# A change to a kernel

A Trainium2 kernel in raw Bass. Each change is traced through the code before it is run; then its result is given, and at the end why.

## The inputs

From the reference program:

~~~python
kernel_name = 'mk_sandwich_d1_jaxref_r8_6a6fe5'
~~~

The reference program's inputs, by name, type and shape:

~~~text
L0_attn_x: float32 [4, 512, 128]
L0_attn_w_qkv: float32 [384, 128]
L0_attn_w_out: float32 [128, 128]
L0_ffn_router_w: float32 [128, 8]
L0_ffn_w1: float32 [8, 128, 128]
L0_ffn_w2: float32 [8, 128, 128]
L0_ffn_shared_gate_up: float32 [128, 256]
L0_ffn_shared_down: float32 [128, 128]
L0_ffn_shared_gate_w: float32 [128, 1]
~~~

## The kernel

This version passes the check below. Parts that the changes do not touch are left out, as marked.

~~~python
import math
from contextlib import ExitStack
import concourse.bass as bass
from concourse import mybir
F32 = mybir.dt.float32
F32R = mybir.dt.float32r
U32 = mybir.dt.uint32
ACT = mybir.ActivationFunctionType
ALU = mybir.AluOpType
AX = mybir.AxisListType
P = 128
B, T, D = 4, 512, 128
NT = T // P
H, HD = 16, 8
G = 4
HG = H // G
KEYS = 64
KB = NT * KEYS
SNAKE = 23
E = 8
RC = E + 2
VW = 32
QSCALE = float(HD) ** -0.5
EPS = 1e-5
MROW = 96
C_ID, C_SEL = 0, P
C_HM = C_SEL + G * 8 * 32
C_ONE = C_HM + HG
C_VM = C_ONE + G * HG
C_VB = C_VM + 2
C_IO = C_VB + VW
C_END = C_IO + E
def snake_parts():
    rows = T // SNAKE
    return rows - rows % 2, rows * SNAKE
def hidden_bank(n):
    return 4 + n % 2 if n < E + 2 else (2, 4, 3)[(n - E - 2) % 3]
def output_bank(m):
    return (3, 0)[m % 2] if m < E + 1 else 5 + (m - E - 1) % 3
def scalar_k(k):
    return k in (-1, 1, 3, 5)
def weighted(m, tiles=NT):
    b, k = m // (E + 1), m % (E + 1) - 1
    mine = [j for j in range(-1, E) if scalar_k(j) == scalar_k(k)]
    return "yb" if scalar_k(k) else "ya", NT * (len(mine) * b + mine.index(k)) + tiles
def sh_count(n):
    b, k = divmod(n, E + 2)
    return (E + 1) * (b - 1) + (1 if k <= 1 else k)
def program(nc, x, w_qkv, w_out, router_w, w1, w2, gate_up, down, gate_w, consts, out):
    rows, tail = snake_parts()
    with ExitStack() as ctx:
        def sb(name, shape, dt=F32):
            return ctx.enter_context(nc.sbuf_tensor(name, shape, dt))
        def sem(name):
            return ctx.enter_context(nc.semaphore(name))
        cst = sb("cst", [P, C_END])
        sel = sb("sel", [P, G, 8, 32], F32R)
        X = sb("X", [P, B, NT, D])
        XN = sb("XN", [P, 2, NT, D])
# ... lines 60 to 72 left out
        Qs = sb("Qs", [P, 2, G, T], F32R)
# ... lines 74 to 82 left out
        Y = sb("Y", [P, NT, D])
        O = sb("O", [P, 2, NT, D])
        oT = sb("oT", [P, T])
        TR = sb("TR", [P, B, NT, D])
        X3 = sb("X3", [P, NT, D])
        XH = sb("XH", [P, B, T], F32R)
        XL = sb("XL", [P, B, T], F32R)
        w1n = sb("w1n", [P, E, D])
        w1h = sb("w1h", [P, E, D], F32R)
# ... lines 92 to 105 left out
        FO = XN
        LG = sb("LG", [P, B, NT, RC])
        DL = sb("DL", [P, B, NT, E + 1])
        EX = sb("EX", [P, B, NT, E + 1])
        EZ = sb("EZ", [P, B, NT])
        PB = sb("PB", [P, B, NT, E])
        M8 = sb("M8", [P, B, NT, 8])
        I8 = sb("I8", [P, B, NT, 8], U32)
        EQ = sb("EQ", [P, B, 2, NT, E])
        CW = sb("CW", [P, B, NT, E])
        nmx = sb("nmx", [P, B, 3, NT])
        SG = sb("SG", [P, B, NT])
        mh = sb("mh", [P, B, NT])
        ST = sb("ST", [P, 4, B, NT, 6])
        MV = sb("MV", [P, 4, B, NT, 2])
        VE = sb("VE", [P, 4, B, NT])
        RS = sb("RS", [P, 4, B, NT])
        NM = sb("NM", [P, 4, B, NT])
        nhalf = sb("nhalf", [P, NT])
        warm = sb("warm", [P, 1])
        base = sb("base", [P, NT, E + 1])
        ps = [ctx.enter_context(nc.psum_tensor(f"bank{i}", [P, 512], F32)) for i in range(8)]
        S1, S2 = ps[0:2], ps[2:4]
        PA, PBk = ps[4], ps[5]
        PC, PD = ps[6], ps[7]
        names = ("ld_cst ld_wqkv ld_wout ld_w1 ld_w2 ld_gu ld_dwn ld_rw "
                 "selr kones vones mzero nhalf_set base_set wT woT_ps wTh wTl woTr "
                 "w1hs w1ls guhs guls rwhs rwls rwz "
                 "xn xT_ps xh xl qc xk qh ql kc kh kl v_ps vb qs_ps qs ks_ps ks kb_d kb_p "
                 "s1 mx mq mT_ps mev s2 ex pv avc at rd on oT_ps oTs y tr x3n x3T_ps x3h x3l rt lg "
                 "nx dl ez sm rs8 pb m8 i8 eq eqs cw z1 sg "
                 "yc h th_s sh0 sh hp ys ya yb pa fa f1 f2 mh_s step").split()
        S = {n: sem(n) for n in names}
        ld_x = [sem(f"ld_x{b}") for b in range(B)]
        st, ag, ve, pw, nm = ([sem(f"{n}{k}") for k in range(4)] for n in ("st", "ag", "ve", "pw", "nm"))
        stored = [sem(f"stored{b}") for b in range(B)]
        ld_id, kdma = sem("ld_id"), sem("kdma")
        ident = cst[:, C_ID:C_ID + P]
        x_v = x.rearrange("b (t p) d -> b p t d", p=P)
        out_v = out.rearrange("b (t p) d -> b p t d", p=P)
        def bank(t, n, w=P):
            return t[:, 0:n * w].rearrange("p (n w) -> p n w", n=n)
        def y_bank(b):
            return PA if b + 1 < B - 1 else S1[0]
        def x3_bank(b):
            return PA if b + 2 < B - 1 else S1[1]
        def s2_bank(n):
            return n % 2 if n < 8 * (B - 1) else 0
        def snake(src, dst):
            s = src[:, 0:rows * SNAKE].rearrange("p (r two c) -> p r two c", two=2, c=SNAKE)
            d = dst[:, 0:rows * SNAKE].rearrange("p (r two c) -> p r two c", two=2, c=SNAKE)
            return [(s[:, :, 0], d[:, :, 0]), (s[:, :, 1, ::-1], d[:, :, 1]), (src[:, tail:T], dst[:, tail:T])]
        def wait_weighted(engine, m):
            name, value = weighted(m)
            engine.wait_ge(S[name], value)
        block = ctx.enter_context(nc.Block())
        @block.sync
        def _(sp):
# ... lines 164 to 171 left out
            sp.dma_start(gun[:], gate_up.rearrange("d (c f) -> d c f", c=2)).then_inc(S["ld_gu"], 16)
            sp.dma_start(w1n[:], w1.rearrange("e d f -> d e f")).then_inc(S["ld_w1"], 16)
            sp.dma_start(w2n[:], w2.rearrange("e f d -> f e d")).then_inc(S["ld_w2"], 16)
            sp.dma_start(dwn[:], down).then_inc(S["ld_dwn"], 16)
            sp.wait_ge(S["kones"], 1)
            for u in range(2):
                for s in range(NT):
                    sp.dma_start(Kb[MROW:P, u, :, s].bitcast(F32), kone[MROW:P].bitcast(F32)).then_inc(kdma, 16)
            for b in range(B):
                sp.wait_ge(S["f2"], NT * (b + 1))
# ... lines 182 to 185 left out
        def _(pool):
# ... lines 187 to 191 left out
            def w_low(lo, full, hi, hs_, n, signal):
                pool.wait_ge(hs_, n)
                nc.gpsimd.tensor_tensor(lo, full, hi.bitcast(F32), ALU.subtract).then_inc(signal, 1)
            def k_blocks(b):
                pool.wait_ge(S["ld_cst"], 16)
                pool.wait_ge(S["ks"], 2 * b + 2)
                if b >= 2:
                    pool.wait_ge(S["s2"], 8 * (b - 1))
                shape = [MROW, NT, HG, KEYS]
                for g in (2, 3):
                    rows_ = Ks[0:MROW, g].bitcast(F32).rearrange("p (s k) -> p s k", s=NT)
                    nc.gpsimd.tensor_tensor(
                        Kb[0:MROW, b % 2, g], rows_.unsqueeze(2).to_broadcast(shape),
                        cst[0:MROW, C_HM:C_HM + HG].unsqueeze(1).unsqueeze(3).to_broadcast(shape),
                        ALU.mult).then_inc(S["kb_p"], 1)
            def key_columns(b):
                if b >= 1:
                    pool.wait_ge(S["v_ps"], b)
                for to, src, done in ((xkh, xTh, "xh"), (xkl, xTl, "xl")):
                    pool.wait_ge(S[done], 3 * (b + 1))
                    nc.gpsimd.tensor_copy(
                        to[:].rearrange("p s (two k) -> p s two k", two=2),
                        src[:, 0:T:2].rearrange("p (s k) -> p s k", s=NT).unsqueeze(2)
                        .to_broadcast([P, NT, 2, KEYS])).then_inc(S["xk"], 1)
            def router_exp(b):
                pool.wait_ge(S["base_set"], 2)
                pool.wait_ge(S["dl"], 2 * (b + 1))
                nc.gpsimd.tensor_tensor(EX[:, b], base[:], DL[:, b], ALU.pow).then_inc(S["ez"], 2)
            def powers(k, b, n=1):
                pool.wait_ge(ve[k], b + n)
                if k == 0 and b == 0:
                    pool.wait_ge(S["nhalf_set"], 1)
                for c in range(b, b + n):
                    nc.gpsimd.tensor_tensor(RS[:, k, c], VE[:, k, c], nhalf[:], ALU.pow).then_inc(pw[k], 1)
# ... lines 226 to 235 left out
            def add_weighted(b):
                for j in (1, 2):
                    pool.wait_ge(S["yb"], weighted((E + 1) * b + 2 * j + 2)[1])
                    if j == 2:
                        pool.wait_ge(S["pa"], 2 * b + 1)
                    nc.gpsimd.tensor_tensor(Tm[:, 0], Tm[:, 0], Tm[:, j], ALU.add).then_inc(S["pa"], 1)
# ... lines 242 to 263 left out
        def _(pe):
            mm, tp = nc.tensor.matmul, nc.tensor.transpose
            def weights_T():
                pe.wait_ge(ld_id, 16)
                pe.wait_ge(S["ld_wqkv"], 16)
                for c in range(3):
                    i = tp(PC[:, c * P:(c + 1) * P], wqkv_n[:, c], ident)
                i.then_inc(S["wT"], 1)
                pe.wait_ge(S["ld_wout"], 16)
                tp(PD[:, 0:P], wout_n[:], ident).then_inc(S["woT_ps"], 1)
            def x_T(b):
                if b >= 1:
                    pe.wait_ge(S["qs"], G * b - 1)
                if b >= 3:
                    pe.wait_ge(S["yc"], b - 2)
                for t in range(NT):
                    pe.wait_ge(S["xn"], NT * b + t + 1)
                    i = tp(PA[:, t * P:(t + 1) * P], XN[:, b % 2, t], ident)
                i.then_inc(S["xT_ps"], 1)
            def split3(out_, wh, wl, vh, vl):
                mm(out_, wh, vh, start=True, stop=False)
                mm(out_, wl, vh, start=False, stop=False)
                return mm(out_, wh, vl, start=False, stop=True)
            def qkv(b):
                pe.wait_ge(S["xh"], 3 * (b + 1))
                pe.wait_ge(S["xl"], 3 * (b + 1))
                if b == 0:
                    pe.wait_ge(S["wTh"], 1)
                    pe.wait_ge(S["wTl"], 1)
                else:
                    pe.wait_ge(S["vb"], NT * b)
                split3(PBk[:], wqkvh[:, 0], wqkvl[:, 0], xTh[:], xTl[:]).then_inc(S["qc"], 1)
                split3(PA[:, 0:KB], wqkvh[:, 1], wqkvl[:, 1], xTh[:, 0:T:2], xTl[:, 0:T:2]).then_inc(S["kc"], 1)
            def select_k(b):
                if b == 0:
                    pe.wait_ge(S["selr"], 1)
                pe.wait_ge(S["kh"], b + 1)
                pe.wait_ge(S["kl"], b + 1)
                for half in range(2):
                    if half == 1:
                        pe.wait_ge(S["qh"], b + 1)
                        pe.wait_ge(S["ql"], b + 1)
                    for g in (0, 1):
                        o = (PA, PBk)[half][0:MROW, g * KB:(g + 1) * KB]
                        mm(o, sel[:, 2 * half + g, 4:7], kch[:], start=True, stop=False)
                        i = mm(o, sel[:, 2 * half + g, 5:8], kcl[:], start=False, stop=True)
                    i.then_inc(S["ks_ps"], 1)
            def select_q(b, g):
                if g < 2:
                    pe.wait_ge(S["ks"], 2 * b + g + 1)
                else:
                    pe.wait_ge(S["qs"], G * b + g - 1)
                o = (PA, PBk)[g % 2][0:MROW, :]
                mm(o, sel[:, g, 0:3], qch[:], start=True, stop=False)
                mm(o, sel[:, g, 2:5], qcl[:], start=False, stop=True).then_inc(S["qs_ps"], 1)
            def values(b):
                pe.wait_ge(S["qs"], G * b + G)
                pe.wait_ge(S["xk"], 2 * b + 2)
                for s in range(NT):
                    o = PBk[:, s * P:(s + 1) * P]
                    mm(o, xkh[:, s], wqkvh[:, 2], start=True, stop=False)
                    mm(o, xkh[:, s], wqkvl[:, 2], start=False, stop=False)
                    i = mm(o, xkl[:, s], wqkvh[:, 2], start=False, stop=True)
                i.then_inc(S["v_ps"], 1)
            def scores_q(b, s):
                for half in range(2):
                    n = (b * NT + s) * 2 + half
                    if half == 0:
                        pe.wait_ge(S["qs"], G * (b + 1))
                        pe.wait_ge(S["kb_d"], HG * (b + 1))
                    else:
                        pe.wait_ge(S["kb_p"], 2 * (b + 1))
                    if n >= 2:
                        pe.wait_ge(S["mx"], n - 1)
                    for j in range(2):
                        g = 2 * half + j
                        i = mm(S1[n % 2][:, j * 256:(j + 1) * 256], Qs[0:MROW, b % 2, g, s * P:(s + 1) * P],
                               Kb[0:MROW, b % 2, g, s], start=True, stop=True)
                    i.then_inc(S["s1"], 1)
            def max_T(b):
                pe.wait_ge(S["mq"], 2 * (b + 1))
                if b >= 1:
                    pe.wait_ge(S["avc"], NT * b)
                for s in range(NT):
                    i = tp(PC[:, s * P:(s + 1) * P], Mq[:, b % 2, s].bitcast(F32), ident)
                i.then_inc(S["mT_ps"], 1)
            def scores_k(b, s, halves=(0, 1)):
                for half in halves:
                    n = (b * NT + s) * 2 + half
                    pe.wait_ge(S["mev"], 2 * b + half + 1)
                    if b == 0 and s == 0 and half == 0:
                        pe.wait_ge(kdma, 16 * 2 * NT)
                    if n >= 2:
                        pe.wait_ge(S["ex"], n if b == B - 1 else n - 1)
                    for j in range(4):
                        g, pr = 2 * half + j // 2, j % 2
                        i = mm(S2[s2_bank(n)][:, j * P:(j + 1) * P],
                               Kb[:, b % 2, g, s, 2 * pr:2 * pr + 2],
                               Qs[:, b % 2, g, s * P:(s + 1) * P], start=True, stop=True)
                    i.then_inc(S["s2"], 1)
            def attend(b, s):
                if s == 0:
                    pe.wait_ge(S["mev"], 2 * b + 2)
                if NT * b + s >= 1:
                    pe.wait_ge(S["avc"], NT * b + s)
                pe.wait_ge(S["vb"], NT * (b + 1))
                pe.wait_ge(S["vones"], 2)
                for half in range(2):
                    n = (b * NT + s) * 2 + half
                    pe.wait_ge(S["ex"], n + 1)
                    for j in range(4):
                        i = mm(PC[j * VW:(j + 1) * VW, (s % 2) * 2 * P + half * P:(s % 2) * 2 * P + (half + 1) * P],
                               Vb[:, b % 2, s, half * 4 + j], Pr[:, n % 4, j], start=True, stop=True)
                i.then_inc(S["pv"], 1)
            def attend_T(b, s):
                pe.wait_ge(S["avc"], NT * b + s + 1)
                if s == 0 and b >= 1:
                    pe.wait_ge(S["oTs"], b)
                if s == 2:
                    pe.wait_ge(S["on"], 2 * b + 1)
                for half in range(2):
                    c = (s % 2) * 2 * P + half * P
                    i = tp(PD[:, c:c + P], AVs[:, s % 2, half * P:(half + 1) * P], ident)
                i.then_inc(S["at"], 1)
            def output_T(b):
                pe.wait_ge(S["on"], 2 * (b + 1))
                for s in range(NT):
                    i = tp(PD[:, s * P:(s + 1) * P], O[:, b % 2, s], ident)
                i.then_inc(S["oT_ps"], 1)
            def project(b):
                pe.wait_ge(S["oTs"], b + 1)
                if b < B - 2:
                    pe.wait_ge(S["qs"], G * (b + 3))
                elif b < B - 1:
                    pe.wait_ge(S["mx"], 8 * B)
                else:
                    wait_weighted(pe, E - 1)
                for s in range(NT):
                    i = mm(y_bank(b)[:, s * P:(s + 1) * P], oT[:, s * P:(s + 1) * P], woT[:], start=True, stop=True)
                i.then_inc(S["y"], 1)
            def moe_in(b):
                pe.wait_ge(S["x3n"], NT * (b + 1))
                if b < B - 3:
                    pe.wait_ge(S["yc"], b + 2)
                else:
                    pe.wait_ge(S["mx"], 8 * B)
                for s in range(NT):
                    i = tp(x3_bank(b)[:, s * P:(s + 1) * P], X3[:, s], ident)
                i.then_inc(S["x3T_ps"], 1)
            def router(b):
                pe.wait_ge(S["x3h"], b + 1)
                pe.wait_ge(S["x3l"], b + 1)
                pe.wait_ge(S["rwhs"], 1)
                pe.wait_ge(S["rwls"], 1)
                for s in range(NT):
                    xh, xl = XH[:, b, s * P:(s + 1) * P], XL[:, b, s * P:(s + 1) * P]
                    o = x3_bank(b)[:, s * RC:(s + 1) * RC]
                    mm(o, xh, rwh[:], start=True, stop=False)
                    mm(o, xh, rwl[:], start=False, stop=False)
                    i = mm(o, xl, rwh[:], start=False, stop=True)
                i.then_inc(S["rt"], 1)
            weights_T()
            x_T(0)
            qkv(0)
            select_k(0)
            for g in range(G):
                select_q(0, g)
            scores_q(0, 0)
            x_T(1)
            values(0)
            scores_q(0, 1)
            qkv(1)
            scores_q(0, 2)
            select_k(1)
            scores_q(0, 3)
            for i in range(B - 1):
                p1 = i + 2 < B
                select_q(i + 1, 0)
                max_T(i)
                for g in range(1, G):
                    select_q(i + 1, g)
                if i >= 1:
                    output_T(i - 1)
                scores_k(i, 0)
                scores_q(i + 1, 0)
                if i >= 1:
                    project(i - 1)
                scores_k(i, 1)
                attend(i, 0)
                scores_q(i + 1, 1)
                if i >= 2:
                    moe_in(i - 2)
                values(i + 1)
# ... lines 457 to 470 left out
                if p1:
                    select_k(i + 2)
                attend_T(i, 2)
                attend(i, 3)
                attend_T(i, 3)
            def hidden(n, wh, wl, b):
                if b == 0:
                    if n == 0:
                        pe.wait_ge(S["vb"], NT * B)
                        pe.wait_ge(S["qs"], G * B)
                        pe.wait_ge(S["yc"], B - 2)
                        pe.wait_ge(S["lg"], B - 3)
                    elif n >= 2:
                        pe.wait_ge(S["sh0"], max(1, n - 2))
                        if n == 3:
                            pe.wait_ge(S["hp"], 1)
                elif n < E + 5:
                    if n == E + 2:
                        pe.wait_ge(S["ex"], 8 * B)
                    elif n == E + 3:
                        pe.wait_ge(S["sh0"], E)
# ... lines 492 to 499 left out
            def outputs(n, lhs, w):
                if n < E + 1:
                    if n == 0:
                        pe.wait_ge(S["ex"], 8 * (B - 1))
                    elif n == 1:
                        pe.wait_ge(S["yc"], B - 1)
                    else:
                        wait_weighted(pe, n - 2)
                elif n < E + 4:
                    pe.wait_ge(*((S["sh0"], E + 1), (S["avc"], NT * B), (S["oTs"], B))[n - E - 1])
                else:
                    wait_weighted(pe, n - 3)
# ... lines 512 to 514 left out
            def gate(b):
                hidden((E + 2) * b, guh[:, 0], gul[:, 0], b)
            def up(b):
                hidden((E + 2) * b + 1, guh[:, 1], gul[:, 1], b)
            def expert_h(b, e):
                hidden((E + 2) * b + 2 + e, w1h[:, e], w1l[:, e], b)
            def shared_o(b):
                pe.wait_ge(S["hp"], b + 1)
                outputs((E + 1) * b, (hs0 if b == 0 else hs)[:, 3], dwn[:])
            def expert_o(b, e):
                if b == 0:
                    pe.wait_ge(S["sh0"], e + 2)
                else:
                    pe.wait_ge(S["sh"], (E + 1) * (b - 1) + e + 2)
                outputs((E + 1) * b + 1 + e, (hs0 if b == 0 else hs)[:, e % 3], w2n[:, e])
# ... lines 530 to 596 left out
        def _(act):
            A = nc.scalar.activation
            act.dma_start(X[:, 0], x_v[0]).then_inc(ld_x[0], 16)
            act.dma_start(cst[:, 0:P], consts[:, 0:P]).then_inc(ld_id, 16)
            def normalise_x(b):
                act.wait_ge(nm[0], b + 1)
                act.wait_ge(ld_x[b], 16)
                if b >= 2:
                    act.wait_ge(S["xT_ps"], b - 1)
                for t in range(NT):
                    A(XN[:, b % 2, t], X[:, b, t], ACT.Identity, scale=RS[:, 0, b, t:t + 1],
                      bias=NM[:, 0, b, t:t + 1]).then_inc(S["xn"], 1)
            def x_high(b):
                act.wait_ge(S["xT_ps"], b + 1)
                if b >= 1:
                    act.wait_ge(S["kc"], b)
                    act.wait_ge(S["xk"], 2 * b)
                for s_, d_ in snake(PA, xTh):
                    A(d_, s_, ACT.Copy).then_inc(S["xh"], 1)
            def max_rows(b, half):
                act.wait_ge(S["mT_ps"], b + 1)
                src = PC[MROW:P, 0:T].unsqueeze(1).to_broadcast([P - MROW, 2, T])
                if b >= 2:
                    act.wait_ge(S["s2"], 8 * (b - 1))
                A(Qs[MROW:P, b % 2, 2 * half:2 * half + 2], src, ACT.Copy).then_inc(S["mev"], 1)
            def qk_high(b):
                act.wait_ge(S["qc"], b + 1)
                if b >= 1:
                    act.wait_ge(S["qs_ps"], G * b)
                A(qch[:], PBk[:], ACT.Copy, scale=QSCALE).then_inc(S["qh"], 1)
                act.wait_ge(S["kc"], b + 1)
                if b >= 1:
                    act.wait_ge(S["ks_ps"], 2 * b)
                A(kch[:], PA[:, 0:KB], ACT.Copy).then_inc(S["kh"], 1)
            def o_copy(b):
                act.wait_ge(S["oT_ps"], b + 1)
                if b >= 1:
                    act.wait_ge(S["y"], b)
                A(oT[:], PD[:], ACT.Copy).then_inc(S["oTs"], 1)
            def y_copy(b):
                act.wait_ge(S["y"], b + 1)
                if b >= 1:
                    act.wait_ge(S["tr"], NT * b)
                A(Y[:], bank(y_bank(b), NT), ACT.Copy).then_inc(S["yc"], 1)
            def q_rows(b, g):
                if b >= 2:
                    act.wait_ge(S["s2"], 8 * (b - 1))
                act.wait_ge(S["qs_ps"], G * b + g + 1)
                A(Qs[0:MROW, b % 2, g], (PA, PBk)[g % 2][0:MROW, :], ACT.Copy).then_inc(S["qs"], 1)
            def k_rows(b, half):
                act.wait_ge(S["ks_ps"], 2 * b + half + 1)
                if b >= 1:
                    act.wait_ge(*((S["kb_d"], HG * b) if half == 0 else (S["kb_p"], 2 * b)))
                A(Ks[0:MROW, 2 * half:2 * half + 2], (PA, PBk)[half][0:MROW, :].rearrange(
                    "p (g n) -> p g n", g=2), ACT.Copy).then_inc(S["ks"], 1)
            def attended(b, s):
                n = NT * b + s
                act.wait_ge(S["pv"], n + 1)
                if n >= 2:
                    act.wait_ge(S["at"], n - 1)
                A(AVs[:, s % 2], PC[:, (s % 2) * 2 * P:(s % 2 + 1) * 2 * P], ACT.Copy).then_inc(S["avc"], 1)
            def exps(b, s, halves=(0, 1)):
                for half in halves:
                    n = (b * NT + s) * 2 + half
                    act.wait_ge(S["s2"], n + 1)
                    if n >= 4:
                        act.wait_ge(S["pv"], (n - 4) // 2 + 1)
                    A(Pr[:, n % 4], bank(S2[s2_bank(n)], 4), ACT.Exp).then_inc(S["ex"], 1)
            def normalise_3(b):
                act.wait_ge(nm[2], b + 1)
                if b >= 1:
                    act.wait_ge(S["x3T_ps"], b)
                for t in range(NT):
                    A(X3[:, t], TR[:, b, t], ACT.Identity, scale=RS[:, 2, b, t:t + 1],
                      bias=NM[:, 2, b, t:t + 1]).then_inc(S["x3n"], 1)
            def x3_high(b):
                act.wait_ge(S["x3T_ps"], b + 1)
                A(XH[:, b], x3_bank(b)[:], ACT.Copy).then_inc(S["x3h"], 1)
            def router_exp(b):
                act.wait_ge(S["dl"], 2 * (b + 1))
                A(EX[:, b, :, 0:E], DL[:, b, :, 0:E], ACT.Exp).then_inc(S["ez"], 1)
                A(EX[:, b, :, E:E + 1], DL[:, b, :, E:E + 1], ACT.Exp, scale=-1.0).then_inc(S["ez"], 1)
# ... lines 679 to 681 left out
            act.wait_ge(S["wT"], 1)
            A(wqkvh[:], bank(PC, 3), ACT.Copy).then_inc(S["wTh"], 1)
            x_high(0)
            act.wait_ge(S["woT_ps"], 1)
            A(woT[:], PD[:, 0:P], ACT.Copy).then_inc(S["woTr"], 1)
            act.wait_ge(S["ld_cst"], 16)
            A(kone[MROW:P], cst[MROW:P, C_ONE:C_ONE + G * HG].rearrange("p (g h) -> p g h", g=G).unsqueeze(3)
              .to_broadcast([P - MROW, G, HG, KEYS]), ACT.Copy).then_inc(S["kones"], 1)
            qk_high(0)
            k_rows(0, 0)
            k_rows(0, 1)
            for g in range(G):
                q_rows(0, g)
            normalise_x(1)
            x_high(1)
            act.wait_ge(S["ld_rw"], 32)
            act.wait_ge(S["rwz"], 1)
            A(rwh[:], rwn[:], ACT.Copy).then_inc(S["rwhs"], 1)
            act.wait_ge(S["ld_gu"], 16)
            A(guh[:], gun[:], ACT.Copy).then_inc(S["guhs"], 1)
            qk_high(1)
            k_rows(1, 0)
            k_rows(1, 1)
            normalise_x(2)
            for i in range(B - 1):
                p1 = i + 2 < B
                q_rows(i + 1, 0)
                max_rows(i, 0)
                max_rows(i, 1)
                for g in range(1, G):
                    q_rows(i + 1, g)
                if i >= 1:
                    o_copy(i - 1)
                exps(i, 0)
                if i >= 1:
                    y_copy(i - 1)
                exps(i, 1)
                attended(i, 0)
                if i >= 2:
# ... lines 721 to 730 left out
                attended(i, 2)
                if p1:
                    k_rows(i + 2, 0)
                    k_rows(i + 2, 1)
                attended(i, 3)
                if i >= 2:
                    router_exp(i - 2)
                if i + 3 < B:
                    normalise_x(i + 3)
                if i == 0:
                    act.wait_ge(S["ld_w1"], 16)
                    A(w1h[:], w1n[:], ACT.Copy).then_inc(S["w1hs"], 1)
            def tanh(k):
                n, m = (0, 0) if k < 0 else (k + 2, k + 1)
                act.wait_ge(S["h"], n + 1)
                if m == 0:
                    act.wait_ge(S["s2"], 8 * (B - 1))
                if m >= 2:
                    act.wait_ge(S["sh0"], m - 1)
                A(th[:, m % 2], ps[hidden_bank(n)][:], ACT.Tanh, scale=0.5).then_inc(S["th_s"], 1)
            def silu(b, k):
                n = (E + 2) * b + (0 if k < 0 else k + 2)
                act.wait_ge(S["h"], n + 1)
                if b == 1 and k < 3:
                    act.wait_ge(S["pv"], NT * B)
                elif k < 0:
                    act.wait_ge(S["ys"], (E + 1) * (b - 1) + 1)
# ... lines 758 to 763 left out
            def weight(b, k):
                n = (E + 1) * b + k + 1
                act.wait_ge(S["ys"], n + 1)
                if k < 0:
                    act.wait_ge(S["sg"], b + 1)
                    act.wait_ge(S["tr"], NT * (b + 1))
                else:
                    act.wait_ge(S["cw"], b + 1)
                    if b >= 1:
                        act.wait_ge(S["fa"], b)
                for t in range(NT):
                    A(acc[:, b, t] if k < 0 else Tm[:, k // 2, t], ps[output_bank(n)][:, t * P:(t + 1) * P], ACT.Copy,
                      scale=SG[:, b, t:t + 1] if k < 0 else CW[:, b, t, k:k + 1]).then_inc(S["yb"], 1)
            def finish_out(b):
                act.wait_ge(S["mh_s"], 2 * (b + 1))
                if b >= 2:
                    act.wait_ge(stored[b - 2], 16)
                for t in range(NT):
                    act.wait_ge(S["f1"], NT * b + t + 1)
                    A(FO[:, b % 2, t], acc[:, b, t], ACT.Identity, bias=mh[:, b, t:t + 1]).then_inc(S["f2"], 1)
            i = B - 1
            max_rows(i, 0)
            max_rows(i, 1)
            tanh(-1)
            o_copy(i - 1)
            exps(i, 0, (0,))
            x3_high(i - 2)
            y_copy(i - 1)
            exps(i, 0, (1,))
            tanh(0)
            exps(i, 1)
            tanh(1)
# ... lines 796 to 832 left out
        def _(dve):
            V = nc.vector
            steps = [0]
            def link(ins):
                steps[0] += 1
                ins.then_inc(S["step"], 1)
                dve.wait_ge(S["step"], steps[0])
            def stats(k, b, tiles):
                for t in range(NT):
                    V.bn_stats(ST[:, k, b, t], tiles[t]).then_inc(st[k], 1)
                for t in range(NT):
                    dve.wait_ge(st[k], NT * b + t + 1)
                    V.bn_aggr(MV[:, k, b, t], ST[:, k, b, t]).then_inc(ag[k], 1)
                dve.wait_ge(ag[k], NT * (b + 1))
                V.tensor_scalar(VE[:, k, b], MV[:, k, b, :, 1], EPS, None, ALU.add).then_inc(ve[k], 1)
            def neg_mean(k, b):
                dve.wait_ge(pw[k], b + 1)
                V.scalar_tensor_tensor(out=NM[:, k, b], in0=MV[:, k, b, :, 0], scalar=-1.0, in1=RS[:, k, b],
                                       op0=ALU.mult, op1=ALU.mult).then_inc(nm[k], 1)
            def stats_x(b):
                dve.wait_ge(ld_x[b], 16)
                stats(0, b, [X[:, b, t] for t in range(NT)])
            def x_low(b):
                dve.wait_ge(S["xh"], 3 * (b + 1))
                if b >= 1:
                    dve.wait_ge(S["kc"], b)
                    dve.wait_ge(S["xk"], 2 * b)
                for (s_, d_), (_, h_) in zip(snake(PA, xTl), snake(PA, xTh)):
                    V.tensor_tensor(d_, s_, h_.bitcast(F32), ALU.subtract).then_inc(S["xl"], 1)
            def qk_low(b):
                dve.wait_ge(S["qh"], b + 1)
                V.scalar_tensor_tensor(out=qcl[:], in0=PBk[:], scalar=QSCALE, in1=qch[:].bitcast(F32),
                                       op0=ALU.mult, op1=ALU.subtract).then_inc(S["ql"], 1)
                dve.wait_ge(S["kh"], b + 1)
                V.tensor_tensor(kcl[:], PA[:, 0:KB], kch[:].bitcast(F32), ALU.subtract).then_inc(S["kl"], 1)
            def v_blocks(b):
                dve.wait_ge(S["v_ps"], b + 1)
                if b >= 2:
                    dve.wait_ge(S["pv"], NT * (b - 1))
                m = cst[:, C_VM:C_VM + 2].unsqueeze(1).unsqueeze(3).to_broadcast([P, 8, 2, HD])
                for s in range(NT):
                    o = Vb[:, b % 2, s, :, 0:2 * HD].rearrange("p j (two c) -> p j two c", two=2)
                    v = PBk[:, s * P:(s + 1) * P].rearrange("p (j two c) -> p j two c", two=2, c=HD)
                    V.tensor_tensor(o, v, m, ALU.mult).then_inc(S["vb"], 1)
            def k_blocks(b):
                dve.wait_ge(S["ks"], 2 * b + 1)
                if b >= 2:
                    dve.wait_ge(S["s2"], 8 * (b - 1))
                for h in range(HG):
                    V.tensor_scalar(Kb[0:MROW, b % 2, 0:2, :, h].rearrange("p g s k -> p (g s) k"),
                                    Ks[0:MROW, 0:2].bitcast(F32).rearrange("p g (s k) -> p (g s) k", k=KEYS),
                                    cst[0:MROW, C_HM + h:C_HM + h + 1], None, ALU.mult).then_inc(S["kb_d"], 1)
            def maxima(b, s):
                for half in range(2):
                    n = (b * NT + s) * 2 + half
                    dve.wait_ge(S["s1"], n + 1)
                    V.tensor_reduce(negm[:, b % 2, s, 8 * half:8 * half + 8], bank(S1[n % 2], 8, KEYS), AX.X,
                                    ALU.max, negate=True).then_inc(S["mx"], 1)
            def max_split(b):
                dve.wait_ge(S["mx"], 8 * (b + 1))
                if b == 0:
                    dve.wait_ge(S["mzero"], 1)
                V.tensor_copy(Mq[:, b % 2, :, MROW:MROW + H], negm[:, b % 2]).then_inc(S["mq"], 1)
                dve.wait_ge(S["mq"], 2 * b + 1)
                V.tensor_tensor(Mq[:, b % 2, :, MROW + H:P], negm[:, b % 2],
                                Mq[:, b % 2, :, MROW:MROW + H].bitcast(F32), ALU.subtract).then_inc(S["mq"], 1)
            def divide(b, c):
                dve.wait_ge(S["at"], NT * b + 2 * c + 2)
                o = PD[:].rearrange("p (j w) -> p j w", w=VW)
                V.reciprocal(rden[:, b % 2, c], o[:, :, 2 * HD:2 * HD + 2]).then_inc(S["rd"], 1)
                dve.wait_ge(S["rd"], 2 * b + c + 1)
                V.tensor_tensor(O[:, b % 2, 2 * c:2 * c + 2].rearrange("p s (j two d) -> p (s j) two d", two=2, d=HD),
                                o[:, :, 0:2 * HD].rearrange("p j (two d) -> p j two d", two=2),
                                rden[:, b % 2, c].unsqueeze(3).to_broadcast([P, H, 2, HD]),
                                ALU.mult).then_inc(S["on"], 1)
            def residual(b):
                dve.wait_ge(S["yc"], b + 1)
                stats(1, b, [Y[:, t] for t in range(NT)])
            def residual2(b):
                neg_mean(1, b)
                for t in range(NT):
                    V.scalar_tensor_tensor(out=TR[:, b, t], in0=Y[:, t], scalar=RS[:, 1, b, t:t + 1],
                                           in1=X[:, b, t], op0=ALU.mult, op1=ALU.add).then_inc(S["tr"], 1)
                dve.wait_ge(S["tr"], NT * (b + 1))
                stats(2, b, [TR[:, b, t] for t in range(NT)])
            def x3_low(b):
                dve.wait_ge(S["x3h"], b + 1)
                V.tensor_tensor(XL[:, b], x3_bank(b)[:], XH[:, b].bitcast(F32), ALU.subtract).then_inc(S["x3l"], 1)
            def route(b):
                dve.wait_ge(S["rt"], b + 1)
                V.tensor_copy(LG[:, b], bank(x3_bank(b), NT, RC)).then_inc(S["lg"], 1)
                dve.wait_ge(S["lg"], b + 1)
                V.tensor_reduce(nmx[:, b, 0], LG[:, b, :, 0:E], AX.X, ALU.max, negate=True).then_inc(S["nx"], 1)
                dve.wait_ge(S["nx"], b + 1)
                V.tensor_tensor(DL[:, b, :, 0:E], LG[:, b, :, 0:E], nmx[:, b, 0].unsqueeze(2).to_broadcast([P, NT, E]),
                                ALU.add).then_inc(S["dl"], 1)
                V.tensor_copy(DL[:, b, :, E:E + 1], LG[:, b, :, E:E + 1]).then_inc(S["dl"], 1)
            def route2(b):
                def wide(a):
                    return a.unsqueeze(2).to_broadcast([P, NT, E])
                dve.wait_ge(S["ez"], 2 * (b + 1))
                V.tensor_scalar(EZ[:, b], EX[:, b, :, E], 1.0, None, ALU.add).then_inc(S["sm"], 1)
                link(V.tensor_reduce(nmx[:, b, 1], EX[:, b, :, 0:E], AX.X, ALU.add))
                dve.wait_ge(S["sm"], b + 1)
                V.reciprocal(SG[:, b], EZ[:, b]).then_inc(S["sg"], 1)
                link(V.reciprocal(nmx[:, b, 2], nmx[:, b, 1]))
                V.tensor_tensor(PB[:, b], EX[:, b, :, 0:E], wide(nmx[:, b, 2]), ALU.mult).then_inc(S["pb"], 1)
                dve.wait_ge(S["pb"], b + 1)
                for t in range(NT):
                    V.max(M8[:, b, t], PB[:, b, t]).then_inc(S["m8"], 1)
                for t in range(NT):
                    dve.wait_ge(S["m8"], NT * b + t + 1)
                    V.max_index(I8[:, b, t], M8[:, b, t], PB[:, b, t]).then_inc(S["i8"], 1)
                dve.wait_ge(S["i8"], NT * (b + 1))
                iota = cst[:, C_IO:C_IO + E].unsqueeze(1).to_broadcast([P, NT, E])
                for j in range(2):
                    V.tensor_tensor(EQ[:, b, j], iota, wide(I8[:, b, :, j]), ALU.is_equal).then_inc(S["eq"], 1)
                dve.wait_ge(S["eq"], 2 * (b + 1))
                link(V.tensor_tensor(EQ[:, b, 0], EQ[:, b, 0], EQ[:, b, 1], ALU.add))
                V.scalar_tensor_tensor(out=CW[:, b], in0=EQ[:, b, 0], scalar=0.5 if b == 0 else 1.0, in1=PB[:, b],
                                       op0=ALU.mult, op1=ALU.mult).then_inc(S["cw"], 1)
# ... lines 954 to 956 left out
            dve.wait_ge(S["wTh"], 1)
            V.tensor_tensor(wqkvl[:], bank(PC, 3), wqkvh[:].bitcast(F32), ALU.subtract).then_inc(S["wTl"], 1)
            x_low(0)
            neg_mean(0, 1)
            dve.wait_ge(S["ld_cst"], 16)
            V.tensor_copy(sel[:].rearrange("p g b c -> p (g b c)"), cst[:, C_SEL:C_HM]).then_inc(S["selr"], 1)
            qk_low(0)
            for u in range(2):
                V.tensor_copy(Vb[:, u].rearrange("p s j c -> p (s j) c"), cst[:, C_VB:C_VB + VW].unsqueeze(1)
                              .to_broadcast([P, NT * H // 2, VW])).then_inc(S["vones"], 1)
            k_blocks(0)
            stats_x(2)
            maxima(0, 0)
            neg_mean(0, 2)
            x_low(1)
            dve.wait_ge(S["vones"], 2)
            v_blocks(0)
            maxima(0, 1)
            qk_low(1)
            maxima(0, 2)
            stats_x(3)
            maxima(0, 3)
            max_split(0)
            k_blocks(1)
            neg_mean(0, 3)
            for i in range(B - 1):
                p1 = i + 2 < B
                maxima(i + 1, 0)
                maxima(i + 1, 1)
                if i >= 1:
                    residual(i - 1)
                v_blocks(i + 1)
                if i >= 2:
                    x3_low(i - 2)
                if p1:
                    x_low(i + 2)
                maxima(i + 1, 2)
# ... lines 994 to 998 left out
                if i >= 2:
                    route(i - 2)
                if i >= 1:
                    neg_mean(2, i - 1)
                maxima(i + 1, 3)
                max_split(i + 1)
                if p1:
                    k_blocks(i + 2)
                divide(i, 1)
                if i >= 2:
                    route2(i - 2)
            def accumulate(b, k):
                n = (E + 1) * b + k + 1
                dve.wait_ge(S["ys"], n + 1)
                if k == 0:
                    dve.wait_ge(S["cw"], b + 1)
                if k == E - 1:
                    dve.wait_ge(S["fa"], b + 1)
                for t in range(NT):
                    if k < E - 1:
                        name, value = weighted(n - (2 if k in (2, 4, 6) else 1), t + 1)
                        dve.wait_ge(S[name], value)
                    V.scalar_tensor_tensor(out=acc[:, b, t], in0=ps[output_bank(n)][:, t * P:(t + 1) * P],
                                           scalar=CW[:, b, t, k:k + 1], in1=acc[:, b, t],
                                           op0=ALU.mult, op1=ALU.add).then_inc(S["ya"], 1)
            def add_other(b):
                dve.wait_ge(S["pa"], 2 * (b + 1))
                dve.wait_ge(S["ya"], weighted((E + 1) * b + E - 1)[1])
                V.tensor_tensor(acc[:, b], acc[:, b], Tm[:, 0], ALU.add).then_inc(S["fa"], 1)
            def norm_out(b):
                dve.wait_ge(S["ya"], weighted((E + 1) * b + E)[1])
                stats(3, b, [acc[:, b, t] for t in range(NT)])
            def finish(b):
                dve.wait_ge(pw[3], b + 1)
                V.tensor_tensor(mh[:, b], MV[:, 3, b, :, 0], RS[:, 3, b], ALU.mult).then_inc(S["mh_s"], 1)
                for t in range(NT):
                    V.scalar_tensor_tensor(out=acc[:, b, t], in0=acc[:, b, t], scalar=RS[:, 3, b, t:t + 1],
                                           in1=TR[:, b, t], op0=ALU.mult, op1=ALU.add).then_inc(S["f1"], 1)
                    if t == 0:
                        dve.wait_ge(S["mh_s"], 2 * b + 1)
                        V.tensor_tensor(mh[:, b], NM[:, 1, b], mh[:, b], ALU.subtract).then_inc(S["mh_s"], 1)
            def silu_0(k):
                n, m = (0, 0) if k < 0 else (k + 2, k + 1)
                dve.wait_ge(S["th_s"], m + 1)
                if k >= 3:
                    dve.wait_ge(S["ys"], k - 1)
                V.scalar_tensor_tensor(out=hs0[:, k % 3 if k >= 0 else 3], in0=th[:, m % 2], scalar=1.0,
                                       in1=ps[hidden_bank(n)][:], op0=ALU.add, op1=ALU.mult).then_inc(S["sh0"], 1)
            def gated(b):
                n = (E + 2) * b + 1
                dve.wait_ge(S["h"], n + 1)
                if b == 0:
                    dve.wait_ge(S["sh0"], 1)
                else:
                    dve.wait_ge(S["sh"], (E + 1) * (b - 1) + 1)
                h_ = (hs0 if b == 0 else hs)[:, 3]
                V.scalar_tensor_tensor(out=h_, in0=h_, scalar=0.5 if b == 0 else 1.0, in1=ps[hidden_bank(n)][:],
                                       op0=ALU.mult, op1=ALU.mult).then_inc(S["hp"], 1)
            i = B - 1
            silu_0(-1)
            x3_low(i - 2)
            gated(0)
            residual(i - 1)
            silu_0(0)
            residual2(i - 1)
            silu_0(1)
            route(i - 2)
            accumulate(0, 0)
            silu_0(2)
            neg_mean(2, i - 1)
            divide(i, 0)
            silu_0(3)
            accumulate(0, 2)
            route2(i - 2)
            silu_0(4)
            divide(i, 1)
# ... lines 1075 to 1124 left out
        half = (p // KEYS == j).astype(np.float32)
# ... lines 1126 to 1129 left out
_INS = ["L0_attn_x", "L0_attn_w_qkv", "L0_attn_w_out", "L0_ffn_router_w", "L0_ffn_w1", "L0_ffn_w2",
        "L0_ffn_shared_gate_up", "L0_ffn_shared_down", "L0_ffn_shared_gate_w"]
def kernel(**inputs):
# ... lines 1133 to 1138 left out
    for n, a in named:
        arrays[f"in_{n}"] = a
        args.append(nc.dram_tensor(f"in_{n}", a.shape, mybir.dt.from_np(a.dtype), kind="ExternalInput").ap())
    out = nc.dram_tensor("out", (B, T, D), F32, kind="ExternalOutput").ap()
# ... lines 1143 to 1146 left out
~~~

## The check

Each version is built for the chip and then run in the instruction-level simulator with its race detector on. The run must end, and the outputs must be finite and agree with the reference within bounds. A version can fail by a data race, a semaphore race, a deadlock, NaN or inf, wrong values, a read of memory that it has not written, or a refusal by the build. The simulator fills memory that was never written with NaN and refuses most reads of bytes that still belong to an earlier tile. The race detector takes semaphore waits and drains, with what follows from them, as order. Queue order serves between TensorE's matmuls and transposes, except in the row-tile case below; on another engine it does not order a compute instruction's write after an earlier compute instruction's read, whatever the distance. It also counts as data races, when nothing orders them, two engines on one PSUM bank and 32-partition quadrant, reads included; two matmuls from different row tiles of one tiling mode into one bank and quadrant; and two Pool instructions in which different Q7 cores both read or both write the same 16 partitions, the cores being counted from each operand's start partition. A wait on an engine's compute instruction covers its earlier compute instructions. Most reads of SBUF or PSUM bytes last written under another tensor's name are refused, padding included.

## Change 1, to the kernel above

~~~diff
--- before.py
+++ after.py
@@ -131,8 +131,8 @@
         names = ("ld_cst ld_wqkv ld_wout ld_w1 ld_w2 ld_gu ld_dwn ld_rw "
                  "selr kones vones mzero nhalf_set base_set wT woT_ps wTh wTl woTr "
                  "w1hs w1ls guhs guls rwhs rwls rwz "
-                 "xn xT_ps xh xl qc xk qh ql kc kh kl v_ps vb qs_ps qs ks_ps ks kb_d kb_p "
-                 "s1 mx mq mT_ps mev s2 ex pv avc at rd on oT_ps oTs y tr x3n x3T_ps x3h x3l rt lg "
+                 "xn xT_ps xh xl qc xk qh ql kc kh kl v_ps vb qs_ps qs_a qs_d ks_ps ks kb_d kb_p "
+                 "s1 mx mq mT_ps mev_a mev_d s2 ex pv avc at rd on oT_ps oTs y tr x3n x3T_ps x3h x3l rt lg "
                  "nx dl ez sm rs8 pb m8 i8 eq eqs cw z1 sg "
                  "yc h th_s sh0 sh hp ys ya yb pa fa f1 f2 mh_s step").split()
         S = {n: sem(n) for n in names}
@@ -273,7 +273,7 @@
                 tp(PD[:, 0:P], wout_n[:], ident).then_inc(S["woT_ps"], 1)
             def x_T(b):
                 if b >= 1:
-                    pe.wait_ge(S["qs"], G * b - 1)
+                    pe.wait_ge(S["qs_a"], 3 * b)
                 if b >= 3:
                     pe.wait_ge(S["yc"], b - 2)
                 for t in range(NT):
@@ -312,12 +312,12 @@
                 if g < 2:
                     pe.wait_ge(S["ks"], 2 * b + g + 1)
                 else:
-                    pe.wait_ge(S["qs"], G * b + g - 1)
+                    pe.wait_ge(S["qs_a"], 3 * b + g - 1)
                 o = (PA, PBk)[g % 2][0:MROW, :]
                 mm(o, sel[:, g, 0:3], qch[:], start=True, stop=False)
                 mm(o, sel[:, g, 2:5], qcl[:], start=False, stop=True).then_inc(S["qs_ps"], 1)
             def values(b):
-                pe.wait_ge(S["qs"], G * b + G)
+                pe.wait_ge(S["qs_d"], b + 1)
                 pe.wait_ge(S["xk"], 2 * b + 2)
                 for s in range(NT):
                     o = PBk[:, s * P:(s + 1) * P]
@@ -329,9 +329,11 @@
                 for half in range(2):
                     n = (b * NT + s) * 2 + half
                     if half == 0:
-                        pe.wait_ge(S["qs"], G * (b + 1))
+                        pe.wait_ge(S["qs_a"], 3 * b + 2)
                         pe.wait_ge(S["kb_d"], HG * (b + 1))
                     else:
+                        pe.wait_ge(S["qs_a"], 3 * b + 3)
+                        pe.wait_ge(S["qs_d"], b + 1)
                         pe.wait_ge(S["kb_p"], 2 * (b + 1))
                     if n >= 2:
                         pe.wait_ge(S["mx"], n - 1)
@@ -350,7 +352,7 @@
             def scores_k(b, s, halves=(0, 1)):
                 for half in halves:
                     n = (b * NT + s) * 2 + half
-                    pe.wait_ge(S["mev"], 2 * b + half + 1)
+                    pe.wait_ge(*((S["mev_d"], b + 1) if half else (S["mev_a"], 2 * b + 2)))
                     if b == 0 and s == 0 and half == 0:
                         pe.wait_ge(kdma, 16 * 2 * NT)
                     if n >= 2:
@@ -363,7 +365,7 @@
                     i.then_inc(S["s2"], 1)
             def attend(b, s):
                 if s == 0:
-                    pe.wait_ge(S["mev"], 2 * b + 2)
+                    pe.wait_ge(S["mev_a"], 2 * b + 2)
                 if NT * b + s >= 1:
                     pe.wait_ge(S["avc"], NT * b + s)
                 pe.wait_ge(S["vb"], NT * (b + 1))
@@ -393,7 +395,7 @@
             def project(b):
                 pe.wait_ge(S["oTs"], b + 1)
                 if b < B - 2:
-                    pe.wait_ge(S["qs"], G * (b + 3))
+                    pe.wait_ge(S["qs_a"], 3 * (b + 3))
                 elif b < B - 1:
                     pe.wait_ge(S["mx"], 8 * B)
                 else:
@@ -438,12 +440,13 @@
             scores_q(0, 3)
             for i in range(B - 1):
                 p1 = i + 2 < B
+                max_T(i)
                 select_q(i + 1, 0)
-                max_T(i)
-                for g in range(1, G):
-                    select_q(i + 1, g)
+                select_q(i + 1, 1)
                 if i >= 1:
                     output_T(i - 1)
+                select_q(i + 1, 2)
+                select_q(i + 1, 3)
                 scores_k(i, 0)
                 scores_q(i + 1, 0)
                 if i >= 1:
@@ -477,7 +480,7 @@
                 if b == 0:
                     if n == 0:
                         pe.wait_ge(S["vb"], NT * B)
-                        pe.wait_ge(S["qs"], G * B)
+                        pe.wait_ge(S["qs_a"], 3 * B)
                         pe.wait_ge(S["yc"], B - 2)
                         pe.wait_ge(S["lg"], B - 3)
                     elif n >= 2:
@@ -613,12 +616,12 @@
                     act.wait_ge(S["xk"], 2 * b)
                 for s_, d_ in snake(PA, xTh):
                     A(d_, s_, ACT.Copy).then_inc(S["xh"], 1)
-            def max_rows(b, half):
+            def max_rows(b):
                 act.wait_ge(S["mT_ps"], b + 1)
-                src = PC[MROW:P, 0:T].unsqueeze(1).to_broadcast([P - MROW, 2, T])
                 if b >= 2:
                     act.wait_ge(S["s2"], 8 * (b - 1))
-                A(Qs[MROW:P, b % 2, 2 * half:2 * half + 2], src, ACT.Copy).then_inc(S["mev"], 1)
+                for g in range(2):
+                    A(Qs[MROW:P, b % 2, g], PC[MROW:P, 0:T], ACT.Copy).then_inc(S["mev_a"], 1)
             def qk_high(b):
                 act.wait_ge(S["qc"], b + 1)
                 if b >= 1:
@@ -642,7 +645,7 @@
                 if b >= 2:
                     act.wait_ge(S["s2"], 8 * (b - 1))
                 act.wait_ge(S["qs_ps"], G * b + g + 1)
-                A(Qs[0:MROW, b % 2, g], (PA, PBk)[g % 2][0:MROW, :], ACT.Copy).then_inc(S["qs"], 1)
+                A(Qs[0:MROW, b % 2, g], (PA, PBk)[g % 2][0:MROW, :], ACT.Copy).then_inc(S["qs_a"], 1)
             def k_rows(b, half):
                 act.wait_ge(S["ks_ps"], 2 * b + half + 1)
                 if b >= 1:
@@ -690,7 +693,7 @@
             qk_high(0)
             k_rows(0, 0)
             k_rows(0, 1)
-            for g in range(G):
+            for g in range(G - 1):
                 q_rows(0, g)
             normalise_x(1)
             x_high(1)
@@ -702,13 +705,13 @@
             qk_high(1)
             k_rows(1, 0)
             k_rows(1, 1)
+            act.wait_ge(S["ld_w1"], 16)
+            A(w1h[:], w1n[:], ACT.Copy).then_inc(S["w1hs"], 1)
             normalise_x(2)
             for i in range(B - 1):
                 p1 = i + 2 < B
-                q_rows(i + 1, 0)
-                max_rows(i, 0)
-                max_rows(i, 1)
-                for g in range(1, G):
+                max_rows(i)
+                for g in range(G - 1):
                     q_rows(i + 1, g)
                 if i >= 1:
                     o_copy(i - 1)
@@ -737,9 +740,6 @@
                     router_exp(i - 2)
                 if i + 3 < B:
                     normalise_x(i + 3)
-                if i == 0:
-                    act.wait_ge(S["ld_w1"], 16)
-                    A(w1h[:], w1n[:], ACT.Copy).then_inc(S["w1hs"], 1)
             def tanh(k):
                 n, m = (0, 0) if k < 0 else (k + 2, k + 1)
                 act.wait_ge(S["h"], n + 1)
@@ -782,8 +782,7 @@
                     act.wait_ge(S["f1"], NT * b + t + 1)
                     A(FO[:, b % 2, t], acc[:, b, t], ACT.Identity, bias=mh[:, b, t:t + 1]).then_inc(S["f2"], 1)
             i = B - 1
-            max_rows(i, 0)
-            max_rows(i, 1)
+            max_rows(i)
             tanh(-1)
             o_copy(i - 1)
             exps(i, 0, (0,))
@@ -882,6 +881,17 @@
                     V.tensor_scalar(Kb[0:MROW, b % 2, 0:2, :, h].rearrange("p g s k -> p (g s) k"),
                                     Ks[0:MROW, 0:2].bitcast(F32).rearrange("p g (s k) -> p (g s) k", k=KEYS),
                                     cst[0:MROW, C_HM + h:C_HM + h + 1], None, ALU.mult).then_inc(S["kb_d"], 1)
+            def max_rows(b):
+                dve.wait_ge(S["mev_a"], 2 * b + 1)
+                if b >= 2:
+                    dve.wait_ge(S["s2"], 8 * (b - 1))
+                V.tensor_copy(Qs[MROW:P, b % 2, 2:4], Qs[MROW:P, b % 2, 0:1].bitcast(F32)
+                              .to_broadcast([P - MROW, 2, T])).then_inc(S["mev_d"], 1)
+            def q_rows(b):
+                if b >= 2:
+                    dve.wait_ge(S["s2"], 8 * (b - 1))
+                dve.wait_ge(S["qs_ps"], G * b + G)
+                V.tensor_copy(Qs[0:MROW, b % 2, G - 1], PBk[0:MROW, :]).then_inc(S["qs_d"], 1)
             def maxima(b, s):
                 for half in range(2):
                     n = (b * NT + s) * 2 + half
@@ -966,6 +976,7 @@
                               .to_broadcast([P, NT * H // 2, VW])).then_inc(S["vones"], 1)
             k_blocks(0)
             stats_x(2)
+            q_rows(0)
             maxima(0, 0)
             neg_mean(0, 2)
             x_low(1)
@@ -981,6 +992,8 @@
             neg_mean(0, 3)
             for i in range(B - 1):
                 p1 = i + 2 < B
+                max_rows(i)
+                q_rows(i + 1)
                 maxima(i + 1, 0)
                 maxima(i + 1, 1)
                 if i >= 1:
@@ -1005,8 +1018,6 @@
                 if p1:
                     k_blocks(i + 2)
                 divide(i, 1)
-                if i >= 2:
-                    route2(i - 2)
             def accumulate(b, k):
                 n = (E + 1) * b + k + 1
                 dve.wait_ge(S["ys"], n + 1)
@@ -1055,9 +1066,11 @@
                 V.scalar_tensor_tensor(out=h_, in0=h_, scalar=0.5 if b == 0 else 1.0, in1=ps[hidden_bank(n)][:],
                                        op0=ALU.mult, op1=ALU.mult).then_inc(S["hp"], 1)
             i = B - 1
+            max_rows(i)
             silu_0(-1)
             x3_low(i - 2)
             gated(0)
+            route2(i - 3)
             residual(i - 1)
             silu_0(0)
             residual2(i - 1)
~~~

### Trace

1. The diff, hunk by hunk.
 - Semaphores: `qs` becomes `qs_a`, `qs_d`; `mev` becomes `mev_a`, `mev_d`.
 - PE waits: `x_T`, `select_q`, `values`, `scores_q`, `scores_k`, `attend`, `project`, `hidden` n=0. Banks PA (4), PBk (5), S1, S2, PC (6).
 - PE loop: `max_T(i)` goes first; `output_T(i-1)` moves between `select_q` 1 and 2.
 - ACT: `max_rows(b)` fills rows 96:128 of Qs groups 0 and 1 by two copies; `q_rows` covers g=0..2; the `w1h` copy moves before `normalise_x(2)`.
 - DVE: new `max_rows(b)` (groups 2, 3 from group 0) and `q_rows(b)` (g=3 from PBk), called in prologue, loop and tail; `route2(0)` moves to the tail.

2. Counts of `qs_a`: three per batch, so batch b ends at 3b+3.
 - `x_T(b)` writes PA and needs g=0 and g=2 of batch b-1 read: `3 * b` is the third copy of b-1. For b=1 that is 3, for b=3 it is 9.
 - `select_q(b,2)` needs g=0 read: 3b+1. `select_q(b,3)` needs g=1 read from PBk: 3b+2. Both match `3 * b + g - 1`.
 - `project(b)` for b=0,1 writes PA in iteration b+1, after batch b+2's queries: `3 * (b + 3)` is the end of batch b+2.
 - `hidden` n=0: 3·4=12, all ACT query copies.

3. Is PBk free after the DVE's g=3 read? `values(b)` waits `S["qs_d"], b + 1`. The ACT read of g=1 was already waited for by `select_q(b,3)`, an earlier PE instruction. Between `select_q(i+1,3)` and `values(i+1)` the printed PE code writes S2, S1, PA, PC and x3 banks, not PBk. `qkv(b)` waits `vb`, whose increments follow `values`. `hidden` n=0 waits `vb` 16, which also puts bank 5 after `qs_d` 4.

4. PSUM collision on PBk: can ACT and DVE read it together? DVE waits `qs_ps` G·b+4, signalled by the g=3 matmul, issued only after `qs_a` 3b+2, so ACT's g=1 read is over. For batches 0 to 2, ACT's next PBk read, a later `qk_high` or `k_rows`, needs `qc` or `ks_ps`, both behind `values` and `qs_d`; for batch 3 it is `tanh(1)`, which waits `h` 4, behind the `vb` 16 wait of `hidden` n=0. Closed both ways.

5. `scores_q(b,s)` reads rows 0:96. Half 0 uses g=0,1 and waits `3 * b + 2`; half 1 uses g=2,3 and waits `3 * b + 3` plus `qs_d` b+1. Every query row is written before its read.

6. `scores_k` reads all 128 rows. Half 0 waits `mev_a` 2b+2, both ACT copies; half 1 waits `mev_d` b+1, incremented by the one DVE copy filling 2:4. Rows 0:96 were covered by the `scores_q` waits of that batch, earlier on PE. b=0 gives 2 and 1; b=3 gives 8 and 4.

7. DVE `max_rows(b)` reads group 0 after `mev_a` 2b+1. ACT makes all increments, and it is strict FIFO, so 2b+1 means the first copy of batch b. The source is no longer PC, so `attend`'s wait on `mev_a` 2b+2 covers every reader of PC. Does ACT's batch b+2 overwrite group 0 under a slow DVE read? ACT waits `s2` 8(b+1), which includes every half 1 of batch b, each behind `mev_d` b+1. The DVE writes for b>=2 wait `s2` 8(b-1), the last reads of that slot's old contents.

8. Operands. The copy starts at partition 96 with 32 partitions, input and output in one quadrant; source `[32, 1, 512]` is broadcast to `[32, 2, 512]`. The output keeps F32R, and its values were already written through F32R, so groups 2 and 3 equal group 0. The g=3 copy takes one PSUM input and writes SBUF. Element alignment holds.

9. `max_T(i)` first: it writes PC after `mq` 2(i+1) and, for i>=1, `avc` 4i. For i=0, the early PC readers `wTh` and `wTl` were waited for in `qkv(0)`. For i>=1, ACT's PC reads of the previous batch precede or equal the `avc` instructions. Could it starve? `max_split(i)` runs on DVE before iteration i and needs `scores_q(i,3)`, not the later `select_q`.

10. Loop cycle test at i=1. PE: `max_T(1)`, selects 0 and 1 of batch 2, `output_T(0)`, selects 2 and 3. ACT: `max_rows(1)` (needs `mT_ps` 2), then `q_rows(2,0..2)`. DVE: `max_rows(1)` (needs `mev_a` 3), `q_rows(2)` (needs `qs_ps` 12). `output_T(0)` needs `on` 2 from `divide(0,1)`, DVE's previous iteration. `select_q(2,2)` needs `qs_a` 7, ACT's first copy. Then `o_copy(0)` follows. No wait points forward. At i=2 the same holds with `on` 4 and `qs_a` 10.

11. Prologue. DVE `q_rows(0)` waits `qs_ps` 4 before `maxima(0,0)`; `select_q(0,3)` needs `qs_a` 2 only. `scores_q(0,0)` needs `kb_d` 4 from `k_blocks(0)`, already earlier on DVE. `normalise_x(2)` needs `neg_mean(0,2)`, after `maxima(0,0)`, which ACT does not block.
 The `w1h` wait: SP issues the w1 load right after the gate load and before its `kones` wait; ACT already waits for `ld_gu` before this point. `w1h` has its own name, and its copy still increments `w1hs` once.

12. Tail. DVE `max_rows(3)` stands before `silu_0(-1)`. Could PE need `sh0` before `max_T(3)`? PE's tail order is left out. In the passing kernel, though, `silu_0(-1)` needs `tanh(-1)`, which already followed ACT's `max_rows` of batch 3, hence `max_T(3)`. An `sh0` wait before `max_T(3)` would already have been a cycle, so none can stand there.

13. `route2(0)`: removed at i=2, it returns as `route2(i - 3)` with i=3, once. It precedes `accumulate(0, 0)` (`cw` 1) in DVE order. Before it come `silu_0(-1)`, `x3_low(1)` and `gated(0)`. These need `tanh(-1)`, `x3_high(1)` and `h` 2; the printed ACT order reaches `x3_high(1)` after `o_copy(2)` and one `exps`, with no wait on `cw` or `sg`. `hidden` n=0 needs `lg` 1, set by `route(0)`, which stayed in the loop. `link` counts in program order, so the moved steps still match. Its buffers are indexed by b, so no neighbour overwrites them.

14. Left out: parts of the PE and ACT tails, Pool's call order and some loop lines; no unseen use of the old names is assumed. Pool's printed functions wait on nothing from `route2`.

15. Weighing: no printed line leaves an access unordered. The riskiest new access is the DVE read of PBk for g=3, closed by `pe.wait_ge(S["qs_d"], b + 1)` in `values`; next is the DVE read of Qs group 0, closed by `mev_d` through `s2`. The residual risk is an unseen order in the tail. The forecast is a pass.

Verdict before the run: it passes the check (chance of passing: 90 in 100).

### Result

The version passed the check.

## Why change 1 passed

A near version failed with a data race:

~~~text
PsumBankConflict: PSUM bank conflict (core 0): DVE READ(bank6) and the earlier Activation READ(bank6) both use PSUM bank 6, partitions 96-127, and nothing orders them: the earlier instruction is Activation instruction #39 and engine DVE is only synchronized with Activation instructions through #33.
Prior Instruction I-1682 : ACT Activation wait:S[mT_ps]>=1 out=[dt.float32r@Qs_set+393216:[[4096, 32], [1, 1024]]] in=[dt.float32@bank6_set+49152:[[512, 32], [0, 2], [1, 512]], 0, 1, 0] func=ActivationFunctionType.Copy  update:S[mev_a]++1
[cut]
~~~

From that version to this one:

~~~diff
--- before.py
+++ after.py
@@ -353,5 +353,5 @@
                 for half in halves:
                     n = (b * NT + s) * 2 + half
-                    pe.wait_ge(S[("mev_a", "mev_d")[half]], b + 1)
+                    pe.wait_ge(*((S["mev_d"], b + 1) if half else (S["mev_a"], 2 * b + 2)))
                     if b == 0 and s == 0 and half == 0:
                         pe.wait_ge(kdma, 16 * 2 * NT)
@@ -366,6 +366,5 @@
             def attend(b, s):
                 if s == 0:
-                    pe.wait_ge(S["mev_a"], b + 1)
-                    pe.wait_ge(S["mev_d"], b + 1)
+                    pe.wait_ge(S["mev_a"], 2 * b + 2)
                 if NT * b + s >= 1:
                     pe.wait_ge(S["avc"], NT * b + s)
@@ -620,8 +619,8 @@
             def max_rows(b):
                 act.wait_ge(S["mT_ps"], b + 1)
-                src = PC[MROW:P, 0:T].unsqueeze(1).to_broadcast([P - MROW, 2, T])
                 if b >= 2:
                     act.wait_ge(S["s2"], 8 * (b - 1))
-                A(Qs[MROW:P, b % 2, 0:2], src, ACT.Copy).then_inc(S["mev_a"], 1)
+                for g in range(2):
+                    A(Qs[MROW:P, b % 2, g], PC[MROW:P, 0:T], ACT.Copy).then_inc(S["mev_a"], 1)
             def qk_high(b):
                 act.wait_ge(S["qc"], b + 1)
@@ -884,8 +883,8 @@
                                     cst[0:MROW, C_HM + h:C_HM + h + 1], None, ALU.mult).then_inc(S["kb_d"], 1)
             def max_rows(b):
-                dve.wait_ge(S["mT_ps"], b + 1)
+                dve.wait_ge(S["mev_a"], 2 * b + 1)
                 if b >= 2:
                     dve.wait_ge(S["s2"], 8 * (b - 1))
-                V.tensor_copy(Qs[MROW:P, b % 2, 2:4], PC[MROW:P, 0:T].unsqueeze(1)
+                V.tensor_copy(Qs[MROW:P, b % 2, 2:4], Qs[MROW:P, b % 2, 0:1].bitcast(F32)
                               .to_broadcast([P - MROW, 2, T])).then_inc(S["mev_d"], 1)
             def q_rows(b):
~~~

The place most easily broken was the split of the max rows over ACT and DVE. Both engines need the transposed maxima in PC, bank 6, partitions 96-127. The near version let both read PC after `mT_ps`, with no wait between the two: the message names the DVE read of bank6 and the earlier Activation read (`wait:S[mT_ps]>=1`, input bank6, update `mev_a`) with nothing ordering them. Two engines on one PSUM bank and quadrant count as a conflict, reads included; the check states it, and the Trainium skill's PSUM page reports the ScalarE-read with VectorE-read pairing as an error on trn2.

This version takes the read of the maxima in PC away from DVE. ACT copies PC into groups 0 and 1, one increment each, and DVE copies group 0 from SBUF: `Qs[MROW:P, b % 2, 0:1].bitcast(F32)` after `dve.wait_ge(S["mev_a"], 2 * b + 1)`. That count means the first ACT copy of batch b. The PE waits follow the new count: `2 * b + 2` for half 0 and for `attend`, which rewrites PC, and `mev_d` at b+1 for half 1.

The other shared bank, PBk, is kept apart by `select_q(b,3)` waiting `3 * b + 2`, so ACT's g=1 read is over before DVE's `qs_ps` wait is met.

The trace in hindsight. Step 7 decided it: "The source is no longer PC", with the first-copy count 2b+1; step 4 closed the same danger on PBk. Recounted, `qs_a` 3b+3, `mev_a` 2b+2 and `mev_d` b+1 hold. Steps 12, 13 and 14 lean on left-out lines: the PE tail and Pool's call order. Step 12 argues from the passing order of `max_rows` before `tanh(-1)` on ACT, not from the PE tail itself. The pass settles these doubts for the simulator run only; nothing about the chip is shown.

To carry over. When work that reads one PSUM bank and quadrant is split between ScalarE and VectorE, check that a wait orders even the two reads, or that one engine reads an SBUF copy; then recount every wait on a semaphore whose increments per batch changed.
